# Delayed issue of the sync-queue stores that follow a compute step: exchange, residual spill and output stores

A Trainium2 kernel in Tile, reviewed for correctness before it was run.

## The reference

~~~python
import numpy as np
import jax
import jax.numpy as jnp
def _softmax(x, axis=-1):
    return jax.nn.softmax(x, axis=axis)
def _gelu(x):
    return jax.nn.gelu(x, approximate=True)
def _silu(x):
    return jax.nn.silu(x)
def _sigmoid(x):
    return jax.nn.sigmoid(x)
def _layernorm(x, axis=-1, eps=1e-5):
    m = jnp.mean(x, axis=axis, keepdims=True)
    v = jnp.var(x, axis=axis, keepdims=True)
    return (x - m) / jnp.sqrt(v + eps)
def _scatter_add(tgt, idx, src, axis=0):
    return tgt.at[idx].add(src)
def _segment_sum(src, seg, n):
    return jax.ops.segment_sum(src, seg, n)
kernel_name = 'mk_adj_preln_d2_adj_512_4bbcff'
def setup_inputs(seed: int = 0):
    np.random.seed(seed)
    _w = jnp.asarray
    def _rec_inputs():
        import jax
        import jax.numpy as jnp
        _gk = jax.random.key(seed)
        x = -0.0003929 + 0.9999 * jax.random.normal(jax.random.fold_in(_gk, 1), (128, 128, 512), jnp.float32)
        _w = (1.0 + jnp.arange(128, dtype=jnp.float32)) ** -0.5
        _w = _w / _w.mean()
        _pij = jnp.clip(0.0625 * _w[:, None] * _w[None, :], 0.0, 1.0)
        _a = jax.random.uniform(jax.random.fold_in(_gk, 2), (128, 128)) < _pij
        _a = jnp.logical_or(_a, jnp.eye(128, dtype=bool))
        _af = _a.astype(jnp.float32)
        _af = _af * jax.random.uniform(jax.random.fold_in(_gk, 3), (128, 128), jnp.float32, 0.05, 1)
        adj = _af
        return x, adj
    x, adj = _rec_inputs()
    def _L0_gnn_setup():
        import jax, jax.numpy as jnp
        import numpy as np
        B, N, D, O = (8, 4096, 512, 512)
        key = jax.random.key(seed)
        k1, k2, k3, k4 = jax.random.split(key, 4)
        x = jax.random.normal(k1, (B, N, D), dtype=jnp.float32)
        adj = jax.random.uniform(k2, (N, N), dtype=jnp.float32)
        weight = jax.random.normal(k3, (D, O), dtype=jnp.float32) * 0.02
        bias = jax.random.normal(k4, (O,), dtype=jnp.float32) * 0.02
        return {'x': x, 'adj': adj, 'weight': weight, 'bias': bias}
    _L0_gnn_all = _L0_gnn_setup()
    _L0_gnn_in = {k: v for k, v in _L0_gnn_all.items() if k in ('weight', 'bias', )}
    del _L0_gnn_all
    def _L1_gnn_setup():
        import jax, jax.numpy as jnp
        import numpy as np
        B, N, D, H = (16, 1025, 512, 8)
        LN_EPS = 1e-05
        def _make_mask(key, n):
            n_proto = n - 1
            adj = jax.random.bernoulli(key, 0.03, (n_proto, n_proto)).astype(jnp.float32)
            adj = jnp.clip(adj + adj.T + jnp.eye(n_proto, dtype=jnp.float32), 0.0, 1.0)
            mask = jnp.zeros((n, n), dtype=jnp.float32)
            mask = mask.at[0, :].set(1.0).at[:, 0].set(1.0)
            mask = mask.at[1:, 1:].set(adj)
            return mask
        key = jax.random.key(seed)
        ks = jax.random.split(key, 7)
        s = 1.0 / np.sqrt(D)
        return {'x': jax.random.normal(ks[0], (B, N, D), dtype=jnp.float32), 'w_qkv': jax.random.uniform(ks[1], (D, 3 * D), dtype=jnp.float32, minval=-s, maxval=s), 'w_proj': jax.random.uniform(ks[2], (D, D), dtype=jnp.float32, minval=-s, maxval=s), 'b_proj': jnp.zeros((D,), dtype=jnp.float32), 'ln_gamma': jnp.ones((D,), dtype=jnp.float32), 'ln_beta': jnp.zeros((D,), dtype=jnp.float32), 'attn_mask': _make_mask(ks[3], N)}
    _L1_gnn_all = _L1_gnn_setup()
    _L1_gnn_in = {k: v for k, v in _L1_gnn_all.items() if k in ('w_qkv', 'w_proj', 'b_proj', 'ln_gamma', 'ln_beta', )}
    del _L1_gnn_all
    return {
        "x": x,
        "adj": adj,
        "L0_gnn_weight": _L0_gnn_in["weight"],
        "L0_gnn_bias": _L0_gnn_in["bias"],
        "L1_gnn_w_qkv": _L1_gnn_in["w_qkv"],
        "L1_gnn_w_proj": _L1_gnn_in["w_proj"],
        "L1_gnn_b_proj": _L1_gnn_in["b_proj"],
        "L1_gnn_ln_gamma": _L1_gnn_in["ln_gamma"],
        "L1_gnn_ln_beta": _L1_gnn_in["ln_beta"],
    }
def reference(x, adj, L0_gnn_weight, L0_gnn_bias, L1_gnn_w_qkv, L1_gnn_w_proj, L1_gnn_b_proj, L1_gnn_ln_gamma, L1_gnn_ln_beta):
    import jax
    import jax.numpy as jnp
    def _L0_gnn_ref(x, adj, weight, bias):
        import jax, jax.numpy as jnp
        import numpy as np
        B, N, D, O = (8, 4096, 512, 512)
        y = jnp.einsum('nm,bmd->bnd', adj, x)
        out = jnp.einsum('bnd,do->bno', y, weight) + bias
        return out
    def _L1_gnn_ref(x, w_qkv, w_proj, b_proj, ln_gamma, ln_beta, attn_mask):
        import jax, jax.numpy as jnp
        import numpy as np
        B, N, D, H = (16, 1025, 512, 8)
        LN_EPS = 1e-05
        def _make_mask(key, n):
            n_proto = n - 1
            adj = jax.random.bernoulli(key, 0.03, (n_proto, n_proto)).astype(jnp.float32)
            adj = jnp.clip(adj + adj.T + jnp.eye(n_proto, dtype=jnp.float32), 0.0, 1.0)
            mask = jnp.zeros((n, n), dtype=jnp.float32)
            mask = mask.at[0, :].set(1.0).at[:, 0].set(1.0)
            mask = mask.at[1:, 1:].set(adj)
            return mask
        b, n, d = x.shape
        hd = d // H
        scale = hd ** (-0.5)
        qkv = (x @ w_qkv).reshape(b, n, 3, H, hd).transpose(2, 0, 3, 1, 4)
        q, k, v = (qkv[0], qkv[1], qkv[2])
        attn = jnp.einsum('bhnd,bhmd->bhnm', q, k) * scale
        attn = jnp.where(attn_mask[None, None] == 0, -jnp.inf, attn)
        attn = jax.nn.softmax(attn, axis=-1)
        o = jnp.einsum('bhnm,bhmd->bhnd', attn, v).transpose(0, 2, 1, 3).reshape(b, n, d)
        o = o @ w_proj + b_proj
        mu = jnp.mean(o, axis=-1, keepdims=True)
        var = jnp.mean(jnp.square(o - mu), axis=-1, keepdims=True)
        ln = (o - mu) * jax.lax.rsqrt(var + LN_EPS) * ln_gamma + ln_beta
        return o + ln
    h = jnp.maximum(_layernorm(x, axis=-1), 0.0)
    x = x + _L0_gnn_ref(h, adj, L0_gnn_weight, L0_gnn_bias)
    h = jnp.maximum(_layernorm(x, axis=-1), 0.0)
    x = x + _L1_gnn_ref(h, L1_gnn_w_qkv, L1_gnn_w_proj, L1_gnn_b_proj, L1_gnn_ln_gamma, L1_gnn_ln_beta, adj)
    return x
~~~

## The kernel before

This version passed the check below.

~~~python
import heapq
from contextlib import ExitStack
import concourse.bass as bass
import concourse.tile as tile
from concourse import mybir
from concourse.masks import make_identity
from concourse._compat import with_exitstack
F32 = mybir.dt.float32
AF = mybir.ActivationFunctionType
ALU = mybir.AluOpType
AX = mybir.AxisListType
P = 128
EPS = 1e-5
MASKED = 1e30
@with_exitstack
def kernel_body(
    ctx: ExitStack,
    tc: tile.TileContext,
    x: bass.AP,
    adj: bass.AP,
    w0: bass.AP,
    b0: bass.AP,
    w_qkv: bass.AP,
    w_proj: bass.AP,
    b_proj: bass.AP,
    gamma: bass.AP,
    beta: bass.AP,
    out: bass.AP,
):
    nc = tc.nc
    B, N, D = x.shape
    H = 8
    HD = D // H
    C = D // P
    G = 4
    Q, R = 4, 32
    F = D // 2
    assert N == P and HD * 2 == P and B % G == 0
    scale = HD ** -0.5
    const = ctx.enter_context(tc.tile_pool(name="const", bufs=1))
    work = ctx.enter_context(tc.tile_pool(name="work", bufs=2))
    stat = ctx.enter_context(tc.tile_pool(name="stat", bufs=8))
    dram = ctx.enter_context(tc.tile_pool(name="dram", bufs=3, space=bass.MemoryType.DRAM))
    psum = ctx.enter_context(tc.tile_pool(name="psum", bufs=1, space=bass.MemoryType.PSUM))
    ctx.enter_context(tc.manual_schedule())
    XS = 8
    LATER = []
    X, H0, YT, X1D, H1, H1T, WQ, QKT, V, S, PT, OT, O, X1B, LEFT0, LEFT1, LEFT2 = ({} for _ in range(17))
    def load(i):
        X[i] = work.tile([P, D], F32, name="x", bufs=XS)
        nc.sync.dma_start(out=X[i], in_=x[i])
    for i in range(2):
        load(i)
    adj_sb = const.tile([P, P], F32)
    nc.scalar.dma_start(out=adj_sb, in_=adj)
    w0_sb = const.tile([P, 7, 2, F], F32)
    wp_sb = const.tile([P, 7, 2, F], F32)
    b0_b = const.tile([P, D], F32)
    bp_b = const.tile([P, D], F32)
    gamma_b = const.tile([P, D], F32)
    beta_b = const.tile([P, D], F32)
    def block(w, row, col):
        return w[row * F:(row + 1) * F, col:col + F].rearrange("(c p) o -> p c o", p=P)
    BLOCKS = (0, 4), (5, 3)
    def load_square(w_sb, w, engs):
        for row, places in enumerate(BLOCKS):
            for col, k in enumerate(places):
                engs[row].dma_start(out=w_sb[:, k], in_=block(w, row, col * F))
    def broadcast(eng, t, src):
        eng.dma_start(out=t, in_=src.partition_broadcast(P))
    def combine(eng, b11, b12, b21, b22, t1, t2, t3, t4):
        eng.tensor_tensor(t1, b12, b11, op=ALU.subtract)
        eng.tensor_tensor(t2, b22, t1, op=ALU.subtract)
        eng.tensor_tensor(t3, b22, b12, op=ALU.subtract)
        eng.tensor_tensor(t4, b21, t2, op=ALU.subtract)
    def combine_square(eng, w):
        combine(eng, w[:, 0], w[:, 4], w[:, 5], w[:, 3], w[:, 1], w[:, 2], w[:, 4], w[:, 6])
    load_square(w0_sb, w0, (nc.scalar, nc.sync))
    for i in range(2, 4):
        load(i)
    broadcast(nc.sync, b0_b, b0)
    KINDS = range(3)
    def qkv_block(kind, row, col):
        return block(w_qkv, row, 2 * D + col * F if kind == 2 else col * D + kind * F)
    SUMS = {(kind, k): dram.tile([P, 2, F], F32, name=f"wt{kind}{k}", bufs=1) for kind in KINDS for k in (1, 2, 4, 6)}
    def load_qkv(kind, *names):
        pieces = []
        for name, bufs, shape in names:
            t = work.tile(shape, F32, name=name, bufs=bufs)
            t = t if len(shape) == 2 else t.rearrange("p a b -> p (a b)") if len(shape) == 3 else \
                t.rearrange("p a b c -> p (a b c)")
            pieces += [t[:, n:n + D].rearrange("p (c o) -> p c o", c=2) for n in range(0, t.shape[1], D)]
        for n in range(4):
            nc.sync.dma_start(out=pieces[n], in_=qkv_block(kind, n // 2, n % 2))
        for k, n in enumerate((0, 4, 5, 3, 6, 2, 7)):
            WQ[0, kind, k] = pieces[n]
        return pieces
    def combine_qkv(eng, t, kind, pieces):
        bs, ts = pieces[:4], pieces[4:8]
        for n, (k, first, second) in enumerate(((1, 1, 0), (2, 3, None), (4, 3, 1), (6, 2, None))):
            second = bs[second] if second is not None else ts[n // 2]
            put(t + 1.5 * n, combine_one, eng, SUMS[kind, k], ts[n], bs[first], second)
    def combine_one(eng, d, t, a, b):
        eng.tensor_tensor(t, a, b, op=ALU.subtract)
        nc.sync.dma_start(out=d, in_=t)
    def fetch(g, kind, k):
        t = WQ[g, kind, k] = work.tile([P, 2, F], F32, name="wq", bufs=5)
        plain = {0: (0, 0), 3: (1, 1), 5: (1, 0)}
        nc.sync.dma_start(out=t, in_=qkv_block(kind, *plain[k]) if k in plain else SUMS[kind, k])
    ident = const.tile([P, P], F32)
    make_identity(nc, ident)
    minus_half = const.tile([P, 2], F32)
    nc.vector.memset(minus_half, -0.5)
    adjT = const.tile([P, P], F32)
    maskb = const.tile([P, P], F32)
    def turn_adj():
        def idle(n):
            p = psum.tile([P, P], F32, tag="c0", name="pidle", bufs=1)
            for _ in range(n):
                nc.tensor.matmul(p, lhsT=ident, rhs=ident, start=True, stop=True)
        idle(5)
        pa = psum.tile([P, P], F32, tag="at", name="pa", bufs=4)
        nc.tensor.transpose(pa, adj_sb, ident)
        nc.scalar.copy(adjT, pa)
        idle(8)
    def make_mask():
        edge = const.tile([P, P], F32)
        some = const.tile([P, 1], F32)
        nc.vector.tensor_scalar(edge, adj_sb, 0.0, None, op0=ALU.not_equal)
        nc.vector.tensor_reduce(some, edge, AX.X, ALU.max)
        nc.vector.reciprocal(some, some)
        nc.vector.tensor_scalar(some, some, 0.0, None, op0=ALU.mult)
        nc.vector.tensor_scalar(edge, edge, 1.0, MASKED, op0=ALU.subtract, op1=ALU.mult)
        nc.vector.tensor_scalar(maskb, edge, some, None, op0=ALU.add)
    def stats_of(srcs):
        w = len(srcs)
        mv = stat.tile([P, 2, nc.vector.BN_AGGR_DIM], F32, name="mv")[:, :w]
        for n, src in enumerate(srcs):
            st = stat.tile([P, nc.vector.BN_STATS_DIM], F32, name="st")
            nc.vector.bn_stats(st, src)
            nc.vector.bn_aggr(mv[:, n], st)
        ve = stat.tile([P, 2], F32, name="ve")[:, :w]
        nc.vector.tensor_scalar(ve, mv[:, :, 1], EPS, None, op0=ALU.add)
        rs = stat.tile([P, 2], F32, name="rs")[:, :w]
        nc.gpsimd.tensor_tensor(rs, ve, minus_half[:, :w], op=ALU.pow)
        shift = stat.tile([P, 2], F32, name="shift")[:, :w]
        def shifts():
            for n in range(w):
                nc.vector.tensor_scalar(shift[:, n:n + 1], mv[:, n, 0:1], rs[:, n:n + 1], -1.0, op0=ALU.mult, op1=ALU.mult)
        return shifts, [dict(bias=shift[:, n:n + 1], scale=rs[:, n:n + 1]) for n in range(w)]
    def exchange(t, b, dst=None):
        w = b.shape[2]
        d = dram.tile([P, Q, w], F32, name=f"d{w}")
        nc.sync.dma_start(out=d, in_=b)
        put(t, exchange_back, b if dst is None else dst, d)
    def exchange_back(dst, d):
        for q in range(Q):
            nc.sync.dma_start(out=dst[q * R:(q + 1) * R, :, :],
                              in_=d[:, q, :].rearrange("(n r) w -> r n w", n=Q))
    def left_factors(t, gap, a11, a12, a21, a22, name):
        s1, s2, s3, s4 = (work.tile(list(a11.shape), F32, name=f"{name}{k}", bufs=1) for k in range(4))
        def combine(k, *a):
            put(t + k * gap, lambda: nc.gpsimd.tensor_tensor(*a[:3], op=a[3]))
        combine(0, s1, a21, a22, ALU.add)
        combine(1, s2, s1, a11, ALU.subtract)
        combine(2, s4, a12, s2, ALU.subtract)
        combine(3, s3, a11, a21, ALU.subtract)
        return a11, s1, s2, s4, s3, a12, a22
    PLAN = (("x", "start", 0), ("y", "start", 3), ("x", "start", 1), ("y", "add", 1), ("x", "add", 3),
            ("z", "add", 0), ("x", "start", 2))
    def seven(tags, product, start, results, after):
        banks = {}
        for k, (b, how, n) in enumerate(PLAN):
            t = yield
            first = k in (0, 1, 5)
            if first:
                banks[b] = psum.tile([P, 2, F], F32, tag=tags[b], name="pz" if b == "z" else f"p{tags[b]}",
                                      bufs=4 if b == "z" else 1)
            product(k, banks[b], first, k in (3, 5, 6))
            if how == "start":
                put(t + after[k], start, n, banks[b])
            else:
                put(t + after[k], add, results[n], banks[b])
    def add(c, p):
        nc.vector.tensor_tensor(c, p.rearrange("p a f -> p (a f)")[:, :c.shape[1]] if len(c.shape) == 2 else p, c,
                                op=ALU.add)
    def norm0(j, t):
        pair = 2 * j, 2 * j + 1
        shifts, args = stats_of([X[i] for i in pair])
        put(t + 3, shifts)
        def relu(i, arg):
            h0 = H0[i] = work.tile([P, D], F32, name="h0", bufs=2)
            nc.scalar.activation(h0, X[i], AF.Relu, **arg)
        def bias(x_):
            nc.gpsimd.tensor_tensor(x_, x_, b0_b, op=ALU.add)
        for i, arg in zip(pair, args):
            put(h0_at(i), relu, i, arg)
            put(h0_at(i) + (6 if i < AHEAD else 2), bias, X[i])
    def mix(i, t):
        p = psum.tile([P, C, P], F32, tag="at", name="pmix", bufs=4)
        for c in range(C):
            nc.tensor.matmul(p[:, c, :], lhsT=H0[i][:, c * P:(c + 1) * P], rhs=adjT, start=True, stop=True)
        del H0[i]
        if i % 2 == 0:
            YT[i // 2] = work.tile([P, C, 2, P], F32, name="yT")
        put(t + 1, nc.scalar.copy, YT[i // 2][:, :, i % 2, :], p)
    def pair_left(j, t, gap, src, left, name):
        y = src.pop(j)
        left[j] = left_factors(t, gap, y[:, 0:2, 0, :], y[:, 2:4, 0, :], y[:, 0:2, 1, :], y[:, 2:4, 1, :], name)
    def pair_chain(left, w_sb, tiles, addend, x, y):
        def product(k, p, first, last):
            for c in range(2):
                nc.tensor.matmul(p[:, 0, :], lhsT=left[k][:, c, :], rhs=w_sb[:, k, c, :], start=first and c == 0,
                                 stop=last and c == 1, skip_group_check=True)
        results = [t[:, n * F:(n + 1) * F] for t in tiles for n in range(2)]
        def start(n, p):
            nc.vector.tensor_tensor(results[n], p[:, 0, :], addend[n // 2][:, n % 2 * F:(n % 2 + 1) * F], op=ALU.add)
        return seven({"x": x, "y": y, "z": "at"}, product, start, results, [1.0] * 7)
    def layer0_whole(i, t):
        p = whole(YT, i, lambda row, col: w0_sb[:, BLOCKS[row][col]])
        put(t + 3.6, nc.vector.tensor_tensor, X[i], p, X[i], ALU.add)
    def layer0(j):
        x01 = X[2 * j], X[2 * j + 1]
        return pair_chain(LEFT0.pop(j), w0_sb, x01, x01, "d0", "d1")
    def norm1(j, t):
        pair = 2 * j, 2 * j + 1
        shifts, args = stats_of([X[i] for i in pair])
        put(t + 3, shifts)
        for n, (i, arg) in enumerate(zip(pair, args)):
            put(t + 3 + n, norm1_out, i, t + 3 + n, arg)
    def norm1_out(i, t, arg):
        h1 = H1[i] = work.tile([P, Q, C, R], F32, name="h1", bufs=4)
        nc.scalar.activation(h1.rearrange("p q c r -> p c q r"), X[i].rearrange("p (c q r) -> p c q r", c=C, q=Q),
                             AF.Relu, **arg)
        exchange(t + 4.5, h1.rearrange("p q c r -> p q (c r)"))
        put(t + (1.5 if i >= AHEAD else 0), keep_x1, i)
    def keep_x1(i):
        if i >= AHEAD:
            nc.gpsimd.tensor_tensor(X[i], X[i], beta_b, op=ALU.add)
        X1D[i] = dram.tile([P, D], F32, name="x1d", bufs=20)
        nc.sync.dma_start(out=X1D[i], in_=X.pop(i))
    def flip(i):
        g, j = divmod(i, G)
        if j == 0:
            H1T[g] = work.tile([P, C, G, P], F32, name="h1T")
        nc.vector.transpose(H1T[g][:, :, j, :].rearrange("p c (q r) -> p q c r", q=Q),
                            H1.pop(i))
    def group_left(g, t, gap):
        h = H1T.pop(g)
        LEFT1[g] = left_factors(t, gap, h[:, 0:2, 0:2, :], h[:, 2:4, 0:2, :], h[:, 0:2, 2:4, :], h[:, 2:4, 2:4, :], "hsum")
    def qkv(g, kind):
        if kind == 0:
            QKT[g] = [work.tile([P, 2 * C, 2, P], F32, name="qkT", bufs=3) for _ in range(2)]
        if kind == 2:
            V[g] = [work.tile([P, 2, D], F32, name="v", bufs=3) for _ in range(2)]
            results = [t[:, :, n * F:(n + 1) * F] for t in V[g] for n in range(2)]
        else:
            results = [t[:, n * C + 2 * kind:n * C + 2 * kind + 2].rearrange("p m b n -> p m (b n)")
                       for t in QKT[g] for n in range(2)]
        def product(k, p, first, last):
            left, w = LEFT1[g][k], WQ.pop((g, kind, k))
            for half in range(2):
                for c in range(2):
                    if kind == 2:
                        lhsT, rhs = left[:, c, half, :], w[:, c, :]
                    else:
                        lhsT, rhs = w[:, c, half * P:(half + 1) * P], left[:, c].rearrange("p b n -> p (b n)")
                    nc.tensor.matmul(p[:, half, :], lhsT=lhsT, rhs=rhs, start=first and half == 0 and c == 0,
                                     stop=last and c == 1, skip_group_check=True)
        def start(n, p):
            nc.scalar.copy(results[n], p)
        odd = (3 * g + kind) % 2
        after = [1.9] * 7
        if kind == 2:
            after[1] = 6.2
        return seven({"x": f"c{odd}", "y": f"c{1 - odd}", "z": "at"}, product, start, results, after)
    def scores(i, t):
        g, j = divmod(i, G)
        qk = QKT[g][j // 2]
        ps = [psum.tile([P, C, P], F32, tag="at", name=f"ps{e}", bufs=4) for e in range(2)]
        for c in range(C):
            for e in range(2):
                r = slice(e * HD, (e + 1) * HD)
                nc.tensor.matmul(ps[e][:, c, :], lhsT=qk[r, c, j % 2, :], rhs=qk[r, C + c, j % 2, :],
                                 start=True, stop=True)
        put(t + 1, softmax_mask, i, ps)
    def softmax_mask(i, ps):
        s = late(0) if spare(i) else work.tile([P, Q, H * R], F32, name="s", bufs=2)
        s = s.rearrange("p q (h r) -> p h q r", h=H)
        m4 = maskb.rearrange("p (q r) -> p q r", q=Q).unsqueeze(1).to_broadcast([P, C, Q, R])
        for e in range(2):
            nc.vector.tensor_tensor(s[:, e * C:(e + 1) * C], ps[e].rearrange("p c (q r) -> p c q r", q=Q), m4, op=ALU.add)
        put(softmax_at(i), softmax_max, i, softmax_at(i), s)
    def softmax_max(i, t, s):
        mx = stat.tile([P, H], F32, name="mx")
        nc.vector.tensor_reduce(mx, s, AX.XY, ALU.max)
        put(t + 1.4, softmax_exp, i, t + 1.4, s, mx)
    def spare(i):
        return i > LATE + 2 and i % 2
    def late(n):
        if not LATER:
            t = work.tile([P, C, G, P], F32, name="h1T").rearrange("p (n c) j m -> p n (c j m)", n=2)
            LATER.extend(t[:, n].rearrange("p (q w) -> p q w", q=Q) for n in range(2))
        return LATER[n]
    def softmax_exp(i, t, s, shift):
        nc.scalar.mul(shift, shift, -scale)
        sm = stat.tile([P, H], F32, name="sm")
        def exps(heads):
            for h in heads:
                nc.scalar.activation(s[:, h], s[:, h], AF.Exp, bias=shift[:, h:h + 1], scale=scale,
                                     accum_out=sm[:, h:h + 1])
        exps(range(H // 2))
        put(t + 2, exps, range(H // 2, H))
        put(t + 4.2, softmax_divide, i, t + 4.2, s, sm)
    def softmax_divide(i, t, e, sm):
        nc.vector.reciprocal(sm, sm)
        e = e.rearrange("p h q r -> p q h r")
        nc.gpsimd.tensor_tensor(e, e, sm.unsqueeze(1).unsqueeze(3).to_broadcast([P, Q, H, R]), op=ALU.mult)
        S[i] = late(1) if spare(i) else work.tile([P, Q, H * R], F32, name="sx", bufs=1)
        exchange(max(t + 5, read_at(i)), e.rearrange("p q h r -> p q (h r)"), S[i])
    def flip_probs(i):
        PT[i] = work.tile([P, 2 * C, P], F32, name="pT", bufs=2)
        nc.vector.transpose(PT[i].rearrange("p h (q r) -> p q h r", q=Q),
                            S.pop(i).rearrange("p q (h r) -> p q h r", h=H))
    def attend(i, t):
        v = V[i // G][i % G // 2][:, i % 2, :]
        p = psum.tile([P, C, P], F32, tag="at", name="po", bufs=4)
        for c in range(C):
            for e in range(2):
                h = (2 * c + e) * HD
                nc.tensor.matmul(p[e * HD:(e + 1) * HD, c, :], lhsT=v[:, h:h + HD],
                                 rhs=PT[i][:, e * C + c, :], start=True, stop=True)
        del PT[i]
        if i % 2 == 0:
            OT[i // 2] = work.tile([P, C, 2, P], F32, name="oT")
        put(t + 1.2, nc.scalar.copy, OT[i // 2][:, :, i % 2, :], p)
    def project(j):
        for b in (2 * j, 2 * j + 1):
            O[b] = work.tile([P, D], F32, name="o", bufs=4)
        return pair_chain(LEFT2.pop(j), wp_sb, (O[2 * j], O[2 * j + 1]), (bp_b, bp_b), "d1", "d0")
    def whole(src, i, rhs):
        p = psum.tile([P, 2, F], F32, tag=f"d{i % 2}", name=f"pd{i % 2}", bufs=1)
        y = src[i // 2] if i % 2 == 0 else src.pop(i // 2)
        for c in range(C):
            for col in range(2):
                nc.tensor.matmul(p[:, col, :], lhsT=y[:, c, i % 2, :], rhs=rhs(c // 2, col)[:, c % 2, :],
                                 start=c == 0 and col == 0, stop=c == C - 1, skip_group_check=True)
        return p.rearrange("p a f -> p (a f)")
    def project_whole(i, t):
        p = whole(OT, i, lambda row, col: wp_b12 if (row, col) == (0, 1) else wp_sb[:, BLOCKS[row][col]])
        O[i] = work.tile([P, D], F32, name="o", bufs=4)
        put(t + 3.6, nc.vector.tensor_tensor, O[i], p, bp_b, ALU.add)
    def reload(i):
        X1B[i] = work.tile([P, D], F32, name="x", bufs=XS) if i >= LATE else work.tile([P, D], F32, name="x1b", bufs=2)
        nc.sync.dma_start(out=X1B[i], in_=X1D.pop(i))
    def finish(batches, t):
        shifts, args = stats_of([O[i] for i in batches])
        put(t + 3, shifts)
        for n, (i, arg) in enumerate(zip(batches, args)):
            put(t + 1 + 3 * n, lambda i=i: nc.gpsimd.tensor_tensor(X1B[i], X1B[i], O[i], op=ALU.add))
            put(t + 3 + 3 * n, finish_out, i, t + 3 + 3 * n, arg)
    def finish_out(i, t, arg):
        n = O.pop(i)
        nc.scalar.activation(n, n, AF.Identity, **arg)
        put(t + 1.5, lambda: nc.gpsimd.tensor_tensor(n, n, gamma_b, op=ALU.mult))
        put(t + 3, finish_last, i, n, X1B.pop(i))
    def finish_last(i, n, x1):
        if i < AHEAD:
            nc.gpsimd.tensor_tensor(n, n, beta_b, op=ALU.add)
        nc.gpsimd.tensor_tensor(n, n, x1, op=ALU.add)
        nc.sync.dma_start(out=out[i], in_=n)
    SLOT, SHORT, STEP = 17.8, 9.6, 4.3
    BEGIN, LAST, AHEAD = -3, B - G, 8
    START = BEGIN * SHORT - 38.5
    later, count = [], [0]
    def put(t, f, *a):
        count[0] += 1
        heapq.heappush(later, (t, count[0], f, a))
    def when(i, us):
        return i * SLOT + us if i >= 0 else i * SHORT + us * SHORT / SLOT
    def mix_at(i):
        return START + i * STEP if i < AHEAD else when(i - 10, (11.6, 9.2)[i % 2])
    def h0_at(i):
        if i < AHEAD:
            return mix_at(i) - (4.6 if i else 1.2)
        return when(i - 11 - i % 2, 13.2 if i % 2 else 12)
    def run(make, times):
        c = []
        def step(t, k):
            if k == 0:
                c.append(make())
                next(c[0])
            try:
                c[0].send(t)
            except StopIteration:
                pass
        for k, t in enumerate(times):
            put(t, step, t, k)
    LATE = LAST - G
    AT = {key: [] for key in "asQpD"}
    t, last = when(LATE, 0), ""
    for key in ("aassQQpQpQpQpQppQp" "aassQQpQpQpQpQppQpQQQQQ" "aassQpQppQp" "aassppQp" "QpQppQpppp"
                "aaD" "aaDDD"):
        AT[key].append(t)
        t += dict(a=0.9, s=0.9, Q=1.73, p=0.87, D=3.46)[key]
        t += 0.2 * (key != last and "a" in (key, last) or key != last and "s" in (key, last))
        last = key
    TAIL = when(LATE, 0)
    def scores_at(i):
        return when(i - i % 2, 2 + i % 2) if i < LATE else AT["s"][i - LATE]
    def softmax_at(i):
        if i < LATE:
            return when(i, 0.5) if i % 2 else scores_at(i) + 3
        return TAIL + (5, 13, 26, 35, 58, 63.5, 70.5, 76)[i - LATE]
    def read_at(i):
        if i < LATE:
            return when(i + 1, 9) if i % 2 else 0
        return TAIL + (16, 24, 37, 46, 69, 74.5, 81.5, 87)[i - LATE]
    def flip_at(i):
        if i < LATE:
            return when(i + 1, 15) if i % 2 else when(i + 2, 7.4)
        return TAIL + (27, 29.5, 56, 58, 73, 78.5, 89.3, 91)[i - LATE]
    def attend_at(i):
        return when(i - i % 2 + 4, i % 2) if i < LATE - 4 else AT["a"][i - LATE + 4]
    PAIR = ((5.6, 8.2, 10.8, 12.5, 15.0, 15.9, 18.5), (3.2, 5.8, 8.4, 10.1, 12.7, 13.5, 16.1))
    GROUP = (3.9, 6.5, 9.05, 13.3, 16.75), (1.5, 4.1, 6.7, 11.0, 14.4)
    for i in range(B):
        if i >= 4:
            put(START - 3 + i if i < 6 else mix_at(i - 6) + 10 if i < AHEAD else when(max(i - 13, (i - 16) / 2), 0), load, i)
        put(mix_at(i), mix, i, mix_at(i))
        put(scores_at(i), scores, i, scores_at(i))
        put(flip_at(i), flip_probs, i)
        put(attend_at(i), attend, i, attend_at(i))
    for j in range(B // 2):
        a, b = 2 * j, 2 * j + 1
        i = a - 8
        if a < AHEAD:
            t = mix_at(a) - (8.5 if a else 5)
            put(t, norm0, j, t)
            for n in (a, b):
                t = mix_at(n) + 5.2
                put(t, layer0_whole, n, t)
            t += 4.4
            flips = (t + 11.7, t + 12.7) if a < G else (t + 16, t + 17)
        else:
            t = when(i - 3, 5.2)
            put(t, norm0, j, t)
            t = when(i - 1, 12)
            put(t, pair_left, j, t, 2.5, YT, LEFT0, "ysum")
            run(lambda j=j: layer0(j), [when(i, p) for p in PAIR[0]])
            t = when(i, PAIR[0][6]) + 1.5
            flips = when(i + 2, 7.5), when(i + 2, 9)
        put(t, norm1, j, t)
        put(flips[0], flip, a)
        put(flips[1], flip, b)
        i = a + 5
        t = attend_at(b) + 2
        if b < LAST:
            put(t, pair_left, j, t, 3.4 if i < LATE else 1.5, OT, LEFT2, "osum")
            n = 7 * (a - LATE + 4) // 2
            times = [when(i, p) for p in PAIR[1]] if i < LATE else AT["p"][n:n + 7]
            run(lambda j=j: project(j), times)
            ends = [((a, b), when(i + 1, 1.2) if i < LATE else times[6] + 2.2)]
        else:
            ends = []
            for n in (a, b):
                t = AT["D"][n - LAST]
                put(t, project_whole, n, t)
                ends.append(((n,), t + 4.6))
        for batches, t in ends:
            for n in batches:
                put(t - 7 + 3 * (n % 2), reload, n)
            put(t, finish, batches, t)
    steps = []
    for g in range(B // G):
        i = g * G - 3
        t, gap = (START + 36.2, 1.4) if g == 0 else (when(i - 1, 13), 4) if i < LATE else (TAIL + 9.8, 2.2)
        put(t, group_left, g, t, gap)
        times = sorted(when(i + n, p) for n in range(G) for p in GROUP[(i + n) % 2] + ((13.1,) if n == 0 else ()))
        if i + G > LATE:
            n = sum(t < TAIL for t in times)
            times[n:] = AT["Q"][:5] if g == LATE // G else AT["Q"][5:]
        for kind in KINDS:
            run(lambda g=g, kind=kind: qkv(g, kind), times[7 * kind:7 * kind + 7])
        steps += [(t, g, n // 7, n % 7) for n, t in enumerate(times)]
    for n, (t, *a) in enumerate(steps):
        if a[0]:
            put(steps[n - 4][0] + 0.1, fetch, *a)
    put(START - 6, turn_adj)
    put(when(-2, 2), make_mask)
    for kind, (t, tiles) in enumerate((
            (START + 25, (("sx", 1, [P, Q, H * R]), ("pT", 2, [P, 2 * C, P]), ("s", 2, [P, Q, H * R]), ("v", 3, [P, 2, D]))),
            (START + 37, (("pT", 2, [P, 2 * C, P]), ("s", 2, [P, Q, H * R])) + (("o", 4, [P, D]),) * 4),
            (START + 48, (("oT", 2, [P, C, 2, P]),) * 2 + (("x1b", 2, [P, D]),) * 2 + (("qkT", 3, [P, 2 * C, 2, P]),)))):
        put(t - 12, lambda kind=kind, t=t, tiles=tiles: combine_qkv(nc.vector, t, kind, load_qkv(kind, *tiles)))
    put(when(-2, 9), combine_square, nc.gpsimd, w0_sb)
    put(START + 8, broadcast, nc.sync, beta_b, beta)
    put(when(0, 12), load_square, wp_sb, w_proj, (nc.sync, nc.sync))
    put(when(1, 3), broadcast, nc.sync, bp_b, b_proj)
    put(when(1, 4), broadcast, nc.sync, gamma_b, gamma)
    put(when(2, 12), combine_square, nc.gpsimd, wp_sb)
    wp_b12 = w0_sb[:, 1]
    put(when(LATE - 1, 6), nc.sync.dma_start, wp_b12, block(w_proj, 0, F))
    while later:
        t, _, f, a = heapq.heappop(later)
        f(*a)
_INS = ["x", "adj", "L0_gnn_weight", "L0_gnn_bias", "L1_gnn_w_qkv", "L1_gnn_w_proj", "L1_gnn_b_proj",
        "L1_gnn_ln_gamma", "L1_gnn_ln_beta"]
_OUTS = [((128, 128, 512), "float32")]
def kernel(**inputs):
    import numpy as _np
    import concourse.bacc as _bacc
    import concourse.tile as _tile
    from concourse import mybir as _mybir
    from concourse.bass_utils import run_bass_kernel_spmd as _run
    nc = _bacc.Bacc("TRN2", target_bir_lowering=False, num_devices=1)
    arrays, args = {}, []
    for name in _INS:
        a = _np.ascontiguousarray(inputs[name])
        arrays[f"in_{name}_dram"] = a
        args.append(nc.dram_tensor(f"in_{name}_dram", a.shape, _mybir.dt.from_np(a.dtype), kind="ExternalInput").ap())
    for i, (shape, dtype) in enumerate(_OUTS):
        dt = _mybir.dt.from_np(_np.dtype(dtype))
        args.append(nc.dram_tensor(f"out_{i}_dram", shape, dt, kind="ExternalOutput").ap())
    with _tile.TileContext(nc) as tc:
        kernel_body(tc, *args)
    r = _run(nc, [arrays], core_ids=[0])
    got = tuple(r.results[0][f"out_{i}_dram"] for i in range(len(_OUTS)))
    return got[0]
~~~

## The change

The sync queue carries nearly all DMA traffic in order, so a store issued right after its producing instruction sits at the head of the queue and holds back loads that are already ready. The change gives three such stores, in `exchange`, the x1 spill and the final output store, each its own place on the timeline, roughly when its producer should have finished. `exchange` takes separate times for the store to DRAM and the read back. The x1 spill and the final output store are put 2, 5 or 1.5 units after the last GpSimd add, and data flow and arithmetic are meant to stay the same.

~~~diff
--- before.py
+++ after.py
@@ -147,13 +147,13 @@
         def shifts():
             for n in range(w):
                 nc.vector.tensor_scalar(shift[:, n:n + 1], mv[:, n, 0:1], rs[:, n:n + 1], -1.0, op0=ALU.mult, op1=ALU.mult)
         return shifts, [dict(bias=shift[:, n:n + 1], scale=rs[:, n:n + 1]) for n in range(w)]
-    def exchange(t, b, dst=None):
+    def exchange(t, t_back, b, dst=None):
         w = b.shape[2]
         d = dram.tile([P, Q, w], F32, name=f"d{w}")
-        nc.sync.dma_start(out=d, in_=b)
-        put(t, exchange_back, b if dst is None else dst, d)
+        put(t, nc.sync.dma_start, d, b)
+        put(t_back, exchange_back, b if dst is None else dst, d)
     def exchange_back(dst, d):
         for q in range(Q):
             nc.sync.dma_start(out=dst[q * R:(q + 1) * R, :, :],
                               in_=d[:, q, :].rearrange("(n r) w -> r n w", n=Q))
@@ -231,15 +231,16 @@
     def norm1_out(i, t, arg):
         h1 = H1[i] = work.tile([P, Q, C, R], F32, name="h1", bufs=4)
         nc.scalar.activation(h1.rearrange("p q c r -> p c q r"), X[i].rearrange("p (c q r) -> p c q r", c=C, q=Q),
                              AF.Relu, **arg)
-        exchange(t + 4.5, h1.rearrange("p q c r -> p q (c r)"))
-        put(t + (1.5 if i >= AHEAD else 0), keep_x1, i)
-    def keep_x1(i):
+        exchange(t + 1.2, t + 4.5, h1.rearrange("p q c r -> p q (c r)"))
+        t += 1.5 if i >= AHEAD else 0
+        put(t, keep_x1, i, t)
+    def keep_x1(i, t):
         if i >= AHEAD:
             nc.gpsimd.tensor_tensor(X[i], X[i], beta_b, op=ALU.add)
         X1D[i] = dram.tile([P, D], F32, name="x1d", bufs=20)
-        nc.sync.dma_start(out=X1D[i], in_=X.pop(i))
+        put(t + (2 if i >= AHEAD else 0), nc.sync.dma_start, X1D[i], X.pop(i))
     def flip(i):
         g, j = divmod(i, G)
         if j == 0:
             H1T[g] = work.tile([P, C, G, P], F32, name="h1T")
@@ -316,9 +317,9 @@
         nc.vector.reciprocal(sm, sm)
         e = e.rearrange("p h q r -> p q h r")
         nc.gpsimd.tensor_tensor(e, e, sm.unsqueeze(1).unsqueeze(3).to_broadcast([P, Q, H, R]), op=ALU.mult)
         S[i] = late(1) if spare(i) else work.tile([P, Q, H * R], F32, name="sx", bufs=1)
-        exchange(max(t + 5, read_at(i)), e.rearrange("p q h r -> p q (h r)"), S[i])
+        exchange(t + 2.2, max(t + 5, read_at(i)), e.rearrange("p q h r -> p q (h r)"), S[i])
     def flip_probs(i):
         PT[i] = work.tile([P, 2 * C, P], F32, name="pT", bufs=2)
         nc.vector.transpose(PT[i].rearrange("p h (q r) -> p q h r", q=Q),
                             S.pop(i).rearrange("p q (h r) -> p q h r", h=H))
@@ -362,14 +363,14 @@
     def finish_out(i, t, arg):
         n = O.pop(i)
         nc.scalar.activation(n, n, AF.Identity, **arg)
         put(t + 1.5, lambda: nc.gpsimd.tensor_tensor(n, n, gamma_b, op=ALU.mult))
-        put(t + 3, finish_last, i, n, X1B.pop(i))
-    def finish_last(i, n, x1):
+        put(t + 3, finish_last, i, t + 3, n, X1B.pop(i))
+    def finish_last(i, t, n, x1):
         if i < AHEAD:
             nc.gpsimd.tensor_tensor(n, n, beta_b, op=ALU.add)
         nc.gpsimd.tensor_tensor(n, n, x1, op=ALU.add)
-        nc.sync.dma_start(out=out[i], in_=n)
+        put(t + (5 if i < LATE else 1.5), nc.sync.dma_start, out[i], n)
     SLOT, SHORT, STEP = 17.8, 9.6, 4.3
     BEGIN, LAST, AHEAD = -3, B - G, 8
     START = BEGIN * SHORT - 38.5
     later, count = [], [0]
~~~

## The check

The check is the build for the chip, then a run in the instruction-level simulator with its race detector on. The run must end, and the outputs must be finite and agree with the reference within bounds. The ways it can end:

A. it passes
B. a data race: two accesses to the same memory (SBUF, PSUM or DRAM) that nothing orders, a PSUM bank conflict among them
C. a semaphore race: a wait that different increments can meet, or an increment or clear that is not ordered with a wait and can change what the wait sees
D. deadlock or hang: instructions wait on each other for ever, whether the build finds the cycle, the simulator stops, or the run times out
E. NaN or inf turns up in an output or on the way
F. wrong values: finite, but they differ from the reference by more than the check allows
G. a read of memory that was never written or still holds another tile's data, or an access out of bounds
H. the build refuses the kernel: no space, an operand or instruction that the hardware rules do not allow, or a check of the builder such as low-precision accumulation
I. the chip stops the program with an error

## The review, before the run

Tile derives its dependencies from the order in which heap entries run. A postponed store is therefore safe only if nothing that runs in between rewrites its source; its slot makes no deadlock if it is still freed before the next first write that needs it.

**Signatures and heap.** `put(t, nc.sync.dma_start, d, b)` uses the positional form that the `wp_b12` load already used. `finish_last(i, t, n, x1)` matches its call. Every new time is at or after the moment of the call, so nothing lands in the past.

**h1 and d128.** The store is at t+1.2, the read back at t+4.5, and `flip` is later still. Nothing writes `h1` in between. The DRAM tile is held for less time than before.

**X spill.** For `i >= AHEAD`, the store of X[a] moves to `when(a-7, 8.7)`. `load(a+8)` needs that slot at `when(a-5, 0)`, so eight slots suffice. In steady state `X1D` is reloaded about 12 slots later.

**Output stores, tag "o", 4 slots.** In steady state the stores fall at `when(i+1, 12.2)` and `when(i+1, 15.2)`, and the pair that reuses those slots comes at `when(i+4, …)`. In the tail, relative to TAIL, O[120] to O[123] are stored at 83.69, 86.69, 94.97 and 97.97. O[124] to O[127] are first written at 91.74, 97.4, 101.06 and 104.52. No slot deadlock.

**s, tag "s", 2 slots.** Even batches now store at `when(i, 12.8)` and odd ones at `when(i, 8.3)`. The next pair of masks is at `when(i+2, 3)` and `when(i+2, 4)`. In the tail, batches 122, 124 and 126 write at 25.4, 56.45 and 69.32, after the stores of 120, 121 and 122 at 12.8, 20.8 and 33.8. Safe.

**late(0): least trust.** `spare(i)` sends batches 123, 125 and 127 to one shared region, `s = late(0) if spare(i) else …`. There is no slot rotation here, so only program order protects it. Times relative to TAIL:

- Batch 125 has `softmax_at` = 63.5. Exp is at 64.9 and divide at 69.1. The old store was at 69.1; the new one, `exchange(t + 2.2, …)`, is at 71.3.
- Batch 127's scores are at `AT["s"][7]`. The first three strings sum to 22.4 + 31.05 + 12.87 = 66.32. The next two a's and one s add 1.1 + 0.9 + 1.1, giving 69.42. `softmax_mask` runs one unit later, at 70.42.

The order used to be store of 125 (69.1), then mask of 127 (70.42). Now the mask of 127 rewrites all eight heads of `late(0)` before the store of 125 is issued. Tile correctly makes that store wait for the new contents, so there is no race and no hang. Batch 125's probabilities are simply replaced by batch 127's raw masked scores. The 123/125 pair is fine (store 42.8, mask 57.55).

**What the wrong data does.** Non-edges in `maskb` are -1e30, and most entries of adj are non-edges. `attend(125)` multiplies these by v and sums over about a hundred nodes, giving around 1e31. `project_whole(125)` keeps that magnitude in O[125]. `stats_of([O[125]])` then squares deviations near 1e31. The Trainium skill's VectorE page gives fp32 compute, so the variance overflows to inf. If `bn_stats` yields plain inf, `pow` gives 0 and the output is finite at about 1e31. If it yields NaN, the output is NaN. Either way a non-finite value appears on the way, before any comparison.

**Unchanged.** PSUM tags and banks, matmul start flags and the weight staging are untouched. `late(1)` is read back at 46, 74.5 and 87 and flipped at 58, 78.5 and 91, so it stays in order.

Chances: A 4%, B 2%, C 1%, D 3%, E 52%, F 35%, G 1%, H 1%, I 1%.

Forecast: E

## The result

The version produced NaN or inf.

~~~text
NonfiniteError: st_22207 has 256 nonfinite elements, 33.33333333333333%
~~~

## The repair

A later version passed the same check. Against the failing version:

~~~diff
--- before.py
+++ after.py
@@ -286,7 +286,7 @@
                                  start=True, stop=True)
         put(t + 1, softmax_mask, i, ps)
     def softmax_mask(i, ps):
-        s = late(0) if spare(i) else work.tile([P, Q, H * R], F32, name="s", bufs=2)
+        s = late((i - LATE - 1) // 2 * (i > LATE + 3)) if spare(i) else work.tile([P, Q, H * R], F32, name="s", bufs=2)
         s = s.rearrange("p q (h r) -> p h q r", h=H)
         m4 = maskb.rearrange("p (q r) -> p q r", q=Q).unsqueeze(1).to_broadcast([P, C, Q, R])
         for e in range(2):
@@ -302,6 +302,8 @@
         if not LATER:
             t = work.tile([P, C, G, P], F32, name="h1T").rearrange("p (n c) j m -> p n (c j m)", n=2)
             LATER.extend(t[:, n].rearrange("p (q w) -> p q w", q=Q) for n in range(2))
+        if n > 1 and len(LATER) == 2:
+            LATER.extend(work.tile([P, C, 2, P], F32, name="yT").rearrange("p c j m -> p c (j m)") for _ in range(2))
         return LATER[n]
     def softmax_exp(i, t, s, shift):
         nc.scalar.mul(shift, shift, -scale)
@@ -317,7 +319,7 @@
         nc.vector.reciprocal(sm, sm)
         e = e.rearrange("p h q r -> p q h r")
         nc.gpsimd.tensor_tensor(e, e, sm.unsqueeze(1).unsqueeze(3).to_broadcast([P, Q, H, R]), op=ALU.mult)
-        S[i] = late(1) if spare(i) else work.tile([P, Q, H * R], F32, name="sx", bufs=1)
+        S[i] = late((i - LATE - 1) // 2 % 2) if spare(i) else work.tile([P, Q, H * R], F32, name="sx", bufs=1)
         exchange(t + 2.2, max(t + 5, read_at(i)), e.rearrange("p q h r -> p q (h r)"), S[i])
     def flip_probs(i):
         PT[i] = work.tile([P, 2 * C, P], F32, name="pT", bufs=2)
~~~

## Which parts matter

Each of these was run through the same check:

- only the part of the repair at lines 289 to 289 (from `s = late(0) if spare(i) else work.tile([P, Q, H * R], F32, name="s", b`) of the failing version: was refused by the build ("IndexError: list index out of range /   line 527, in kernel: kernel_body(tc, *args) /   line 507, in kernel_body: f(*a)")
- only the part of the repair at lines 305 to 305 (from `return LATER[n]`) of the failing version: produced NaN or inf, as before
- only the part of the repair at lines 320 to 320 (from `S[i] = late(1) if spare(i) else work.tile([P, Q, H * R], F32, name="sx`) of the failing version: produced NaN or inf, as before
- the repair without its part at lines 289 to 289 (from `s = late(0) if spare(i) else work.tile([P, Q, H * R], F32, name="s", b`) of the failing version: produced NaN or inf, as before
- the repair without its part at lines 305 to 305 (from `return LATER[n]`) of the failing version: was refused by the build ("IndexError: list index out of range /   line 527, in kernel: kernel_body(tc, *args) /   line 507, in kernel_body: f(*a)")
- the repair without its part at lines 320 to 320 (from `S[i] = late(1) if spare(i) else work.tile([P, Q, H * R], F32, name="sx`) of the failing version: passed the check

## Why

**The fault.** `exchange` used to issue its store to DRAM at once. It now postpones it with `put(t, nc.sync.dma_start, d, b)`, and `softmax_divide` calls it as `exchange(t + 2.2, ...)`. For three batches the source of that store is a fixed buffer without slot rotation: `s = late(0) if spare(i) else ...`. With `LATE` = 120, `spare(i)` holds for batches 123, 125 and 127.

Heap times relative to `TAIL`:

| Event | Time |
|---|---|
| 125 max, `softmax_at` | 63.5 |
| 125 exponentials start | 64.9 |
| 125 divide; store before the change | 69.1 |
| 127 scores, `AT["s"][7]` | 69.42 |
| 127 `softmax_mask` writes `late(0)` | 70.42 |
| 125 store after the change | 71.3 |
| 127 max | 76 |

Before the change, the code issued 125's store and then 127's mask. Afterwards the two are swapped. Tile orders accesses in the order in which the code issues them, so the store waits for the mask and copies 127's raw masked scores. That order is enforced, which fits a run in which no race was reported.

**From there to the message.** `MASKED` is 1e30, so every non-edge in those scores is about -1e30. The block goes through `exchange_back`, `flip_probs` and `attend(125)` as though it held probabilities. O[125] is then of order 1e30 or more, still finite. `finish` takes `stats_of([O[125]])`, where squared deviations near 1e60 exceed the fp32 range.

The tool names `st_22207`, and `st` is the `bn_stats` output. 256 elements at 33.33% make 768, or 6 per partition on 128 partitions. The 256 bad ones average two of the six per partition. That fits two fields built from squares overflowing in every row while the other four stay finite.

**The repair.** Line 289 gives each spare batch its own source: the index is 0 for 123, 2 for 125 and 3 for 127. The lines added before `return LATER[n]` supply entries 2 and 3 from two `yT` tiles. Each holds 4·2·128 = 1024 floats per partition, the same as `Q * H * R`.

The runs show that both are needed:

- Line 289 alone ends in `IndexError: list index out of range`, since `LATER` has two entries.
- The lines at 305 alone change nothing, because no caller asks for an index above 1.
- The repair without line 320 passes.

Line 320, which alternates the destination `S[i]`, is therefore not part of the cure. Run alone it leaves the NaN or inf.

This is a cure and not a silenced check: 127's mask no longer writes the bytes that 125's store reads, whatever their order. Postponing only the x1 and output stores while keeping this one at the divide should also work (not run).

**Not settled.** No run ties `st_22207` to batch 125, and the layout of the six fields is not printed. Whether the final output would have been non-finite or finite and wrong is also not shown.

## On a chip

The fault would do harm on a chip too: the program itself orders 127's mask before 125's store, so batch 125's probabilities are lost whatever checks the run. This rests on the code. The Trainium skill's page "VectorE: DVE Perf Modes" gives fp32 compute, which supports the overflow, but nothing shown says what the chip's `bn_stats` would write.

## The review in hindsight

The forecast was right and the cause was found. The deciding step was to treat `late(0)` apart from the tagged tiles: "There is no slot rotation here, so only program order protects it". The review then summed the `AT` strings to 69.42 and set 70.42 against 71.3.

Noting that Tile would make the store wait for the new contents ruled out a race and a hang. Following the value 1e30 through to `stats_of([O[125]])` separated E from F, since the square overflows in the statistics before any comparison. The tool stopped on an `st` tile.

Its other slot counts (h1, X, o, s) are not contradicted: the repair leaves those postponed stores where they are, and the repaired version passes. No real flaw shows.

## What to carry to other kernels

When a store is moved later in program order, list every later write to its source and compare the two times for each pair of trips, the irregular tail included. Buffers handed out once and reused by hand need this most, since no slot rotation protects them. A scheduler that orders accesses as the code issues them will faithfully order the wrong contents, so a clean race report says nothing about such a swap. Large mask constants that escape into data meant to be probabilities can surface as overflow in a later variance.
